# A change to a kernel

A Trainium2 kernel in Tile for eight cores. Each change is traced through the code before it is run; then its result is given, and at the end why.

## The inputs

From the reference program:

~~~python
kernel_name = 'mk_flamingo_gated_d1_seqx_r4_cf50c5'
~~~

The reference program's inputs, by name, type and shape, before any split over the cores:

~~~text
x: bfloat16 [8, 256, 512]
ctx_2048: bfloat16 [8, 256, 512]
g_xattn: bfloat16 [1]
g_ffn: bfloat16 [1]
L0_xattn_Wq: bfloat16 [512, 512]
L0_xattn_Wk: bfloat16 [128, 512]
L0_xattn_Wv: bfloat16 [128, 512]
L0_xattn_Wfc: bfloat16 [512, 512]
L0_xattn_bfc: bfloat16 [512]
L0_ffn_router_weight: bfloat16 [8, 512]
L0_ffn_sh_gate: bfloat16 [2048, 512]
L0_ffn_sh_up: bfloat16 [2048, 512]
L0_ffn_sh_down: bfloat16 [512, 2048]
L0_ffn_r_gate: bfloat16 [256, 512]
L0_ffn_r_up: bfloat16 [256, 512]
L0_ffn_r_down: bfloat16 [512, 256]
~~~

## The kernel

This version passes the check below.

~~~python
from concourse import mybir
from concourse.masks import make_identity
BF = mybir.dt.bfloat16
F32 = mybir.dt.float32
I32 = mybir.dt.int32
AF = mybir.ActivationFunctionType
OP = mybir.AluOpType
AX = mybir.AxisListType
ALL = ("core_a", "core_b", "hbm")
SHIFT = 0.3
PAD = 12
S_LO, S_HI = 1e-30, 1e30
def input_shard_spec():
    return {
        "x": (ALL, None, None),
        "ctx_2048": (ALL, None, None),
        "L0_xattn_Wfc": (ALL, None),
        "L0_ffn_sh_gate": (ALL, None),
        "L0_ffn_sh_up": (ALL, None),
        "L0_ffn_sh_down": (None, ALL),
        "L0_ffn_r_gate": (ALL, None),
        "L0_ffn_r_up": (ALL, None),
        "L0_ffn_r_down": (ALL, None),
    }
def kernel(tc, ins, outs):
    nc = tc.nc
    out = outs[0]
    from contextlib import ExitStack
    PE, ACT, DVE, POOL = mybir.EngineType.PE, mybir.EngineType.Activation, mybir.EngineType.DVE, mybir.EngineType.Pool
    with ExitStack() as ctx:
        cst = ctx.enter_context(tc.sbuf_pool(name="cst", bufs=1))
        wk = ctx.enter_context(tc.sbuf_pool(name="wk", bufs=2))
        ps = ctx.enter_context(tc.psum_pool(name="ps", bufs=1))
        def T(shape, dt, name):
            return cst.tile(shape, dt, name=name)
        def bank(tag, shape, dt=F32, bufs=1):
            return ps.tile(list(shape), dt, name=tag, tag=tag, bufs=bufs)
        SC = lambda shape=(128, 2, 512), dt=F32: bank("sc", shape, dt, bufs=2)
        GU = lambda shape=(128, 512), dt=F32: bank("gu", shape, dt, bufs=2)
        M = lambda shape=(128, 512), dt=F32: bank("m", shape, dt)
        DN = lambda shape=(128, 512), dt=F32: bank("dn", shape, dt)
        cs = lambda c: slice(c * 128, (c + 1) * 128)
        ctx.enter_context(tc.manual_schedule(engines={PE, ACT, DVE, POOL}))
        x_sb = T([128, 2, 512], BF, "x_sb")
        ctx_sb = T([128, 2, 512], BF, "ctx_sb")
        wk_sb = T([128, 512], BF, "wk_sb")
        wv_sb = T([128, 512], BF, "wv_sb")
        wq_sb = T([128, 4, 512], BF, "wq_sb")
        fc_sb = T([64, 512], BF, "fc_sb")
        g_sb = T([128, 2, 512], BF, "g_sb")
        u_sb = T([128, 2, 512], BF, "u_sb")
        d_sb = T([128, 4, 256], BF, "d_sb")
        rg_sb = T([32, 512], BF, "rg_sb")
        ru_sb = T([32, 512], BF, "ru_sb")
        rd_sb = T([64, 256], BF, "rd_sb")
        rt_sb = T([8, 512], BF, "rt_sb")
        bfc_sb = T([128, 512], BF, "bfc_sb")
        gx_sb = T([128, 2], BF, "gx_sb")
        xv = ins["x"][0].rearrange("(t p) d -> p t d", p=128)
        wqv = ins["L0_xattn_Wq"].rearrange("(b p) d -> p b d", p=128)
        gv = ins["L0_ffn_sh_gate"].rearrange("(b p) d -> p b d", p=128)
        uv = ins["L0_ffn_sh_up"].rearrange("(b p) d -> p b d", p=128)
        sp, aq = nc.sync.dma_start, nc.scalar.dma_start
        sp(out=x_sb[:, 0], in_=xv[:, 0])
        aq(out=wq_sb[:, 0:2], in_=wqv[:, 0:2])
        sp(out=wk_sb[:], in_=ins["L0_xattn_Wk"][:, :])
        aq(out=ctx_sb[:], in_=ins["ctx_2048"][0].rearrange("(t p) d -> p t d", p=128))
        sp(out=x_sb[:, 1], in_=xv[:, 1])
        sp(out=fc_sb[:], in_=ins["L0_xattn_Wfc"][:, :])
        sp(out=rg_sb[:], in_=ins["L0_ffn_r_gate"][:, :])
        sp(out=ru_sb[:], in_=ins["L0_ffn_r_up"][:, :])
        sp(out=g_sb[:, 0], in_=gv[:, 0])
        sp(out=u_sb[:, 0], in_=uv[:, 0])
        sp(out=wq_sb[:, 2:4], in_=wqv[:, 2:4])
        sp(out=wv_sb[:], in_=ins["L0_xattn_Wv"][:, :])
        sp(out=gx_sb[:, 0:1], in_=ins["g_xattn"][:].partition_broadcast(128))
        sp(out=gx_sb[:, 1:2], in_=ins["g_ffn"][:].partition_broadcast(128))
        sp(out=g_sb[:, 1], in_=gv[:, 1])
        sp(out=u_sb[:, 1], in_=uv[:, 1])
        sp(out=d_sb[:], in_=ins["L0_ffn_sh_down"].rearrange("(b p) d -> p b d", p=128))
        sp(out=rd_sb[:], in_=ins["L0_ffn_r_down"][:, :])
        sp(out=rt_sb[:], in_=ins["L0_ffn_router_weight"][:, :])
        sp(out=bfc_sb[:], in_=ins["L0_xattn_bfc"][:].partition_broadcast(128))
        wz = T([128, 512], BF, "wz")
        nc.vector.memset(wz[:].bitcast(F32), 0.0)
        mhalf = T([128, 1], F32, "mhalf")
        nc.vector.memset(mhalf[:], -0.5)
        warm = T([128, 1], F32, "warm")
        nc.scalar.activation(warm[:], mhalf[:], AF.Exp)
        ones = T([128, 128], BF, "ones")
        nc.gpsimd.memset(ones[:], 1.0)
        ident = T([128, 128], BF, "ident")
        make_identity(nc, ident[:])
        va = T([128, 2, 8, 17], BF, "va")
        nc.gpsimd.memset(va[:], 1.0)
        ak = T([128, 1], F32, "ak")
        nc.vector.tensor_reduce(ak[:], ident[:].rearrange("p (j e) -> p j e", e=32)[:, :, 0:16], axis=AX.XY, op=OP.add)
        lo = T([128, 1], F32, "lo")
        nc.vector.tensor_scalar(lo[:], ak[:], -1e38, None, op0=OP.mult)
        nk = T([128, 1], F32, "nk")
        nc.vector.tensor_scalar(nk[:], ak[:], 3 * SHIFT, -2 * SHIFT, op0=OP.mult, op1=OP.add)
        wqT = T([128, 4, 2, 4, 128], BF, "wqT")
        wkT = T([128, 4, 2, 128], BF, "wkT")
        wvT = T([128, 4, 128], BF, "wvT")
        V, A, G = nc.vector.tensor_copy, nc.scalar.copy, nc.gpsimd.tensor_copy
        def ln_stats(src, tagp):
            st = wk.tile([128, 6], F32, name=tagp + "st")
            nc.vector.bn_stats(st[:], src)
            mv = wk.tile([128, 2], F32, name=tagp + "mv")
            nc.vector.bn_aggr(mv[:], st[:])
            ve = wk.tile([128, 1], F32, name=tagp + "ve")
            nc.vector.tensor_scalar(ve[:], mv[:, 1:2], 1e-5, None, op0=OP.add)
            rs = wk.tile([128, 1], F32, name=tagp + "rs")
            nc.gpsimd.tensor_tensor(rs[:], ve[:], mhalf[:], op=OP.pow)
            return mv, rs
        def ln_apply(dst, src, mv, rs):
            nc.vector.tensor_scalar(dst, src, mv[:, 0:1], rs[:], op0=OP.subtract, op1=OP.mult)
        ctxT = T([128, 4, 256], BF, "ctxT")
        xn = T([128, 2, 512], BF, "xn")
        xnT = T([128, 2, 4, 128], BF, "xnT")
        kT = T([128, 2, 256], BF, "kT")
        qT = T([128, 2, 2, 512], BF, "qT")
        def wq_T(b, pt):
            for c in range(4):
                nc.tensor.transpose(pt[:, c, :], wq_sb[:, b, cs(c)], ident[:])
        def wq_cp(b, pt, cp):
            for jj in range(2):
                g = 2 * b + jj
                s, j = g // 4, g % 4
                cp(wqT[:, :, s, :, 32 * j:32 * j + 32].rearrange("p c h (r d) -> p c h r d", d=16),
                   pt[:, :, 64 * jj:64 * jj + 64].rearrange("p c (h o d) -> p c h o d", o=1, d=16).broadcast_to([128, 4, 4, 2, 16]))
        def T4(pt, src, cols=4):
            for c in range(cols):
                nc.tensor.transpose(pt[:, c, :], src[:, cs(c)], ident[:])
        def q_mm(s, t, pq, hhs=range(4)):
            for hh in hhs:
                for c in range(4):
                    nc.tensor.matmul(pq[:, cs(hh)], wqT[:, c, s, hh, :], xnT[:, t, c, :], start=(c == 0), stop=(c == 3))
        def q_cp(s, t, pq):
            nc.vector.tensor_scalar(qT[:, s, t, :], pq[:], 0.25, lo[:], op0=OP.mult, op1=OP.max)
        def k_mm(s, pk):
            for c in range(4):
                nc.tensor.matmul(pk[:], wkT[:, c, s, :], ctxT[:, c, :], start=(c == 0), stop=(c == 3))
        def k_cp(s, pk, act):
            km = wk.tile([128, 1], F32, name="km")
            nc.vector.tensor_reduce(km[:], pk[:], axis=AX.X, op=OP.max, apply_absolute_value=True)
            kb = wk.tile([128, 1], F32, name="kb")
            nc.vector.tensor_tensor(kb[:], km[:], nk[:], op=OP.mult)
            if act:
                nc.scalar.activation(kT[:, s, :], pk[:], AF.Identity, bias=kb[:], scale=ak[:])
            else:
                nc.vector.tensor_scalar(kT[:, s, :], pk[:], ak[:], kb[:], op0=OP.mult, op1=OP.add)
        def heat(tile_, n):
            for _ in range(n):
                nc.tensor.matmul(tile_, ones[:], wz[:, 0:tile_.shape[-1]], start=True, stop=True)
        P = [T([128, 2, 4, 4, 128], BF, f"P{s}") for s in range(2)]
        at = [T([128, 512], BF, f"at{t}") for t in range(2)]
        aT = [T([128, 4, 128], BF, f"aT{t}") for t in range(2)]
        den = T([128, 4, 16], F32, "den")
        def p2_tile(t, s, k, mT=None, hot=0):
            kt, jp = k // 2, k % 2
            sc = SC()
            heat(sc[:, 0, :], hot)
            for i in range(2):
                j = 2 * jp + i
                r = slice(32 * j, 32 * j + 32)
                nc.tensor.matmul(sc[:, i, :], kT[r, s, cs(kt)], qT[r, s, t, :], start=True, stop=(mT is None))
                if mT is not None:
                    nc.tensor.matmul(sc[:, i, :], ones[r, :], mT[r], start=False, stop=True)
            nc.scalar.activation(P[s][:, kt, 2 * jp:2 * jp + 2].rearrange("p j h q -> p (j h q)"),
                                 sc[:].rearrange("p i n -> p (i n)"), AF.Exp)
        def av(t, s):
            po = M([128, 16, 17])
            for j in range(4):
                for hh in range(4):
                    for kt in range(2):
                        nc.tensor.matmul(po[:, 4 * j + hh, :], P[s][:, kt, j, hh, :], va[:, kt, 4 * s + j, :],
                                         start=(kt == 0), stop=(kt == 1))
            rc = den[:, 2 * t + s, :].rearrange("p (h o) -> p h o", o=1)
            nc.vector.reciprocal(rc, po[:, :, 16:17])
            nc.vector.tensor_tensor(at[t][:, s * 256:(s + 1) * 256].rearrange("p (h d) -> p h d", d=16),
                                    po[:, :, 0:16], rc.broadcast_to([128, 16, 16]), op=OP.mult)
        def at_T(t, s, pool, cp):
            pa = pool([128, 2, 128], BF)
            T4(pa, at[t][:, s * 256:(s + 1) * 256], 2)
            cp(aT[t][:, 2 * s:2 * s + 2, :], pa[:])
        pA = T([128, 512], BF, "pA")
        pB = T([128, 1024], BF, "pB")
        pC = T([128, 1024], BF, "pC")
        pD = T([128, 1152], BF, "pD")
        aA = T([128, 8, 512], BF, "aA")
        aB = T([128, 8, 1024], BF, "aB")
        aC = T([128, 8, 1024], BF, "aC")
        aD = T([128, 8, 1152], BF, "aD")
        rtT = T([128, 4, 8], BF, "rtT")
        def tr(groups, cps, pool=None):
            pt = (pool or GU)([128, sum(n * len(srcs) for _, srcs, n in groups)], BF)
            o = 0
            for _, srcs, n in groups:
                for sap in srcs:
                    nc.tensor.transpose(pt[:, o:o + n], sap, ident[0:n, 0:n])
                    o += n
            o = 0
            for (dst, srcs, n), cp in zip(groups, cps):
                cp(dst, pt[:, o:o + n * len(srcs)])
                o += n * len(srcs)
        def send(a, p):
            with tc.collective(replica_groups=[list(range(8))], shared_outs=[a[:]], sems=1) as cc:
                inc = cc.remote_dma_broadcast_einops(a[:], p[:], remote_sem=cc.sems[0], repeat="R p f -> S p R f")
                cc.wait_inc(cc.sems[0], inc, acquire=[a[:]])
        C4 = lambda t_: [t_[:, cs(c)] for c in range(4)]
        cv = lambda a, o, c, n: a[:, :, o:o + c * n].rearrange("p r (c n) -> p r c n", c=c)
        fcw = cv(aA, 0, 4, 64)
        rgw, ruw = cv(aA, 256, 4, 32), cv(aA, 384, 4, 32)
        gw = [cv(aB, 0, 4, 128), cv(aC, 0, 4, 128)]
        uw = [cv(aB, 512, 4, 128), cv(aC, 512, 4, 128)]
        dw = aD[:, :, 0:1024]
        rdw = cv(aD, 1024, 2, 64)
        rgp = T([128, 2, 4, 128], BF, "rgp")
        rup = T([128, 2, 4, 128], BF, "rup")
        x1 = T([128, 2, 512], F32, "x1")
        xn2T = T([128, 2, 4, 128], BF, "xn2T")
        tg = T([128, 2], F32, "tg")
        tgh = T([128, 1], F32, "tgh")
        bt = T([128, 512], F32, "bt")
        xb = T([128, 2, 512], F32, "xb")
        def fc_mm(t, s, pf):
            for c in (2 * s, 2 * s + 1):
                nc.tensor.matmul(pf[:], aT[t][:, c, :], fcw[:, :, c, :], start=(c == 0), stop=(c == 3))
        def chain1(t, pf):
            nc.vector.scalar_tensor_tensor(x1[:, t, :], pf[:].rearrange("p r n -> p (r n)"), tg[:, 0:1], xb[:, t, :], op0=OP.mult, op1=OP.add)
            return ln_stats(x1[:, t, :], "l2")
        def chain2(t, ln):
            xn2 = wk.tile([128, 512], BF, name="xn2")
            ln_apply(xn2[:], x1[:, t, :], *ln)
            return xn2
        def chain3(t, xn2, pool):
            pa = pool([128, 4, 128], BF)
            T4(pa, xn2)
            V(xn2T[:, t], pa[:])
        ys = [T([128, 8, 512], BF, f"ys{t}") for t in range(2)]
        hs = [[T([128, 2, 128], BF, f"h{t}{k}") for k in range(9)] for t in range(2)]
        cw = [T([128, 1], F32, f"cw{t}") for t in range(2)]
        rhs = lambda t, c: xn2T[:, t, c, :]
        def router(t):
            pl = M([128, 8])
            for c in range(4):
                nc.tensor.matmul(pl[:], rhs(t, c), rtT[:, c, :], start=(c == 0), stop=(c == 3))
            top = wk.tile([128, 8], F32, name="top")
            nc.vector.max(top[:], pl[:])
            nt = wk.tile([128, 1], F32, name="nt")
            nc.vector.tensor_scalar(nt[:], top[:, 0:1], -1.0, None, op0=OP.mult)
            e2 = wk.tile([128, 2], F32, name="e2")
            sm = wk.tile([128, 1], F32, name="sm")
            nc.scalar.activation(e2[:], top[:, 0:2], AF.Exp, bias=nt[:], accum_out=sm[:])
            def rest():
                rs = wk.tile([128, 1], F32, name="rsm")
                nc.vector.reciprocal(rs[:], sm[:])
                w2 = wk.tile([128, 2], F32, name="w2")
                nc.vector.tensor_scalar(w2[:], e2[:], rs[:], None, op0=OP.mult)
                nc.vector.tensor_reduce(cw[t][:], w2[:], axis=AX.X, op=OP.add)
                nc.vector.tensor_tensor(cw[t][:], cw[t][:], tgh[:], op=OP.mult)
            return rest
        def gu(t, k, pg):
            if k == 0:
                ws = [lambda c, w=w, q=q: w[:, q, c, :] for w in (rgp, rup) for q in range(2)]
            else:
                b, rp = (k - 1) // 4, (k - 1) % 4
                ws = [lambda c, w=w[b], r=2 * rp + i: w[:, r, c, :] for w in (gw, uw) for i in range(2)]
            for n, w in enumerate(ws):
                for c in range(4):
                    nc.tensor.matmul(pg[:, n, :], w(c), rhs(t, c), start=(c == 0), stop=(c == 3))
            th = wk.tile([128, 2, 128], F32, name="th", bufs=3)
            nc.scalar.activation(th[:], pg[:, 0:2, :], AF.Tanh, scale=0.5)
            return th, pg
        def gu2(t, k, st):
            th, pg = st
            a = wk.tile([128, 2, 128], F32, name="sa", bufs=3)
            nc.vector.scalar_tensor_tensor(a[:], th[:], 1.0, pg[:, 0:2, :], op0=OP.add, op1=OP.mult)
            nc.vector.tensor_tensor(hs[t][k][:], a[:], pg[:, 2:4, :], op=OP.mult)
        x1r = [T([128, 512], F32, f"x1r{t}") for t in range(2)]
        def dn_r(t, pd):
            for q in range(2):
                nc.tensor.matmul(pd[:], hs[t][0][:, q, :], rdw[:, :, q, :], start=(q == 0), stop=(q == 1))
            nc.vector.scalar_tensor_tensor(x1r[t][:], pd[:].rearrange("p r n -> p (r n)"), cw[t][:], x1[:, t, :], op0=OP.mult, op1=OP.add)
        def dn_s(t, k, pd):
            b, rp = (k - 1) // 4, (k - 1) % 4
            for i in range(2):
                nc.tensor.matmul(pd[:], hs[t][k][:, i, :], dw[:, 2 * rp + i, b * 512:(b + 1) * 512],
                                 start=(k == 1 and i == 0), stop=(k == 8 and i == 1))
        def end(t, pd):
            y = T([128, 512], BF, f"y{t}")
            nc.vector.scalar_tensor_tensor(y[:], pd[:], tgh[:], x1r[t][:], op0=OP.mult, op1=OP.add)
            send(ys[t], y)
            nc.sync.dma_start(out=out[:, t * 128:(t + 1) * 128, :].rearrange("r p d -> p r d"), in_=ys[t][:])
        G4 = (128, 4, 128)
        B4 = ([128, 4, 128], BF)
        hot = DN()
        heat(hot[:], 7)
        ln0 = ln_stats(x_sb[:, 0, :], "l1")
        q0, q1 = GU(*B4), GU(*B4)
        wq_T(0, q0)
        wq_T(1, q1)
        wq_cp(0, q0, V)
        wq_cp(1, q1, A)
        pw = DN(*B4)
        T4(pw, wk_sb)
        ln_apply(xn[:, 0, :], x_sb[:, 0, :], *ln0)
        wkv = wkT[:].rearrange("p c s (j r d) -> p (c s j) r d", r=2, d=16)
        V(wkv, pw[:].rearrange("p c (g o d) -> p (c g) o d", o=1, d=16).broadcast_to([128, 32, 2, 16]))
        pc = SC((128, 4, 256), BF)
        for c in range(4):
            for t in range(2):
                nc.tensor.transpose(pc[:, c, cs(t)], ctx_sb[:, t, cs(c)], ident[:])
        A(ctxT[:], pc[:])
        px = M(*B4)
        T4(px, xn[:, 0, :])
        V(xnT[:, 0], px[:])
        ln1 = ln_stats(x_sb[:, 1, :], "l1")
        tr([(pA[:, 0:256], C4(fc_sb), 64), (pA[:, 256:512], C4(rg_sb) + C4(ru_sb), 32)], [A, A], SC)
        send(aA, pA)
        tr([(pB[:], C4(g_sb[:, 0]) + C4(u_sb[:, 0]), 128)], [A], M)
        send(aB, pB)
        pk = DN((128, 256))
        k_mm(0, pk)
        pq = SC((128, 512))
        q_mm(0, 0, pq)
        k_cp(0, pk, True)
        q_cp(0, 0, pq)
        q2, q3 = GU(*B4), GU(*B4)
        wq_T(2, q2)
        wq_T(3, q3)
        nc.scalar.activation(tg[:], gx_sb[:], AF.Tanh)
        nc.gpsimd.tensor_scalar(tgh[:], tg[:, 1:2], 0.5, None, op0=OP.mult)
        nc.gpsimd.tensor_scalar(bt[:], bfc_sb[:], tg[:, 0:1], None, op0=OP.mult)
        nc.gpsimd.tensor_tensor(xb[:, 0, :], x_sb[:, 0, :], bt[:], op=OP.add)
        nc.gpsimd.tensor_tensor(xb[:, 1, :], x_sb[:, 1, :], bt[:], op=OP.add)
        p2_tile(0, 0, 0, hot=4)
        p2_tile(0, 0, 1)
        wq_cp(2, q2, V)
        wq_cp(3, q3, V)
        pt = M(*B4)
        T4(pt, wv_sb)
        pk = DN((128, 256))
        k_mm(1, pk)
        V(wvT[:], pt[:])
        k_cp(1, pk, False)
        ln_apply(xn[:, 1, :], x_sb[:, 1, :], *ln1)
        p2_tile(0, 0, 2)
        pv = GU([128, 2, 128])
        for kt in range(2):
            for c in range(4):
                nc.tensor.matmul(pv[:, kt, :], ctxT[:, c, cs(kt)], wvT[:, c, :], start=(c == 0), stop=(c == 3))
        pq = M()
        q_mm(1, 0, pq, (0, 1))
        p2_tile(0, 0, 3)
        q_mm(1, 0, pq, (2, 3))
        V(va[:, :, :, 0:16], pv[:].rearrange("p k (g d) -> p k g d", d=16))
        q_cp(1, 0, pq)
        px = DN(*B4)
        T4(px, xn[:, 1, :])
        V(xnT[:, 1], px[:])
        tr([(pC[:], C4(g_sb[:, 1]) + C4(u_sb[:, 1]), 128)], [V])
        send(aC, pC)
        p2_tile(0, 1, 0)
        p2_tile(0, 1, 1)
        pq = M()
        q_mm(0, 1, pq)
        q_cp(0, 1, pq)
        p2_tile(0, 1, 2)
        av(0, 0)
        for q in range(2):
            nc.gpsimd.tensor_copy(rgp[:, q].rearrange("p c (r n) -> p r c n", r=4), rgw[:, 4 * q:4 * q + 4])
            nc.gpsimd.tensor_copy(rup[:, q].rearrange("p c (r n) -> p r c n", r=4), ruw[:, 4 * q:4 * q + 4])
        p2_tile(0, 1, 3)
        pq = DN()
        q_mm(1, 1, pq)
        at_T(0, 0, GU, V)
        q_cp(1, 1, pq)
        p2_tile(1, 0, 0)
        tr([(pD[:, 0:1024], [d_sb[:, o, cs(b)] for b in range(2) for o in range(4)], 128)], [V])
        tr([(pD[:, 1024:1152], [rd_sb[:, cs(c)] for c in range(2)], 64), (rtT[:].rearrange("p c n -> p (c n)"), C4(rt_sb), 8)], [V, V])
        p2_tile(1, 0, 1)
        av(0, 1)
        send(aD, pD)
        p2_tile(1, 0, 2)
        pf0 = DN((128, 8, 64))
        fc_mm(0, 0, pf0)
        at_T(0, 1, GU, V)
        p2_tile(1, 0, 3)
        fc_mm(0, 1, pf0)
        ln = chain1(0, pf0)
        p2_tile(1, 1, 0)
        hot = GU()
        heat(hot[:], 6)
        av(1, 0)
        p2_tile(1, 1, 1)
        xn2 = chain2(0, ln)
        p2_tile(1, 1, 2)
        hot = GU()
        heat(hot[:], 4)
        chain3(0, xn2, DN)
        at_T(1, 0, M, V)
        s0 = gu(0, 1, GU(G4))
        p2_tile(1, 1, 3)
        s1 = gu(0, 2, GU(G4))
        gu2(0, 1, s0)
        pf1 = DN((128, 8, 64))
        fc_mm(1, 0, pf1)
        gu2(0, 2, s1)
        av(1, 1)
        s0 = gu(0, 3, GU(G4))
        at_T(1, 1, M, A)
        s1 = gu(0, 4, GU(G4))
        gu2(0, 3, s0)
        fc_mm(1, 1, pf1)
        s0 = gu(0, 0, SC(G4))
        ln = chain1(1, pf1)
        gu2(0, 4, s1)
        mm = T([128, 2], F32, "mm")
        nc.vector.tensor_reduce(mm[:, 0:1], den[:], axis=AX.XY, op=OP.max)
        nc.vector.tensor_reduce(mm[:, 1:2], den[:], axis=AX.XY, op=OP.min)
        b0 = T([128, 1], F32, "b0")
        nc.vector.tensor_scalar(b0[:], mm[:, 0:1], 1.0 / S_LO, None, op0=OP.is_gt)
        bad = T([128, 1], BF, "bad")
        nc.vector.scalar_tensor_tensor(bad[:], mm[:, 1:2], 1.0 / S_HI, b0[:], op0=OP.is_lt, op1=OP.add)
        s1 = gu(0, 5, SC(G4))
        xn2 = chain2(1, ln)
        gu2(0, 0, s0)
        pb = M([1, 1])
        nc.tensor.matmul(pb[:], bad[:], ones[:, 0:1], start=True, stop=True)
        flag = T([1, 1], I32, "flag")
        V(flag[:], pb[:])
        s0 = gu(0, 6, GU(G4))
        chain3(1, xn2, M)
        gu2(0, 5, s1)
        s1 = gu(0, 7, SC(G4))
        gu2(0, 6, s0)
        fv = nc.values_load(flag[0:1, 0:1], min_val=0, max_val=256)
        s0 = gu(0, 8, GU(G4))
        rest0 = router(0)
        gu2(0, 7, s1)
        s1 = gu(1, 1, SC(G4))
        rest0()
        gu2(0, 8, s0)
        s0 = gu(1, 2, GU(G4))
        gu2(1, 1, s1)
        dn_r(0, SC((128, 8, 64)))
        gu2(1, 2, s0)
        pd0 = DN()
        for k in range(1, 9):
            dn_s(0, k, pd0)
        with tc.If(fv > 0):
            Mp = T([128, 4, 128], BF, "Mp")
            nc.vector.memset(Mp[:].bitcast(F32), 0.0)
            mTs = T([128, 4, 128], BF, "mTs")
            for t in range(2):
                for s in range(2):
                    for j in range(4):
                        r = slice(32 * j, 32 * j + 32)
                        sc = SC((128, 4, 256))
                        for hh in range(4):
                            nc.tensor.matmul(sc[:, hh, :], qT[r, s, t, cs(hh)], kT[r, s, :], start=True, stop=True)
                        mx = wk.tile([128, 4], F32, name="mx")
                        nc.vector.tensor_reduce(mx[:], sc[:], axis=AX.X, op=OP.max, negate=True)
                        V(Mp[:, :, 32 * j], mx[:])
                        nc.vector.tensor_tensor(Mp[:, :, 32 * j + 1], mx[:], Mp[:, :, 32 * j], op=OP.subtract)
                    pm = M([128, 4, 128], BF)
                    for hh in range(4):
                        nc.tensor.transpose(pm[:, hh, :], Mp[:, hh, :], ident[:])
                    V(mTs[:], pm[:])
                    for k in range(4):
                        p2_tile(t, s, k, mTs)
                    av(t, s)
                    at_T(t, s, GU, V)
                pf = GU((128, 8, 64))
                fc_mm(t, 0, pf)
                fc_mm(t, 1, pf)
                chain3(t, chain2(t, chain1(t, pf)), M)
            router(0)()
            for k in range(9):
                gu2(0, k, gu(0, k, GU(G4)))
            dn_r(0, GU((128, 8, 64)))
            for k in range(1, 9):
                dn_s(0, k, pd0)
            for k in (1, 2):
                gu2(1, k, gu(1, k, GU(G4)))
            heat(GU()[:], PAD)
        rest1 = router(1)
        s0 = gu(1, 3, SC(G4))
        end(0, pd0)
        rest1()
        s1 = gu(1, 4, GU(G4))
        gu2(1, 3, s0)
        s0 = gu(1, 5, SC(G4))
        gu2(1, 4, s1)
        pd1 = DN()
        dn_s(1, 1, pd1)
        s1 = gu(1, 6, GU(G4))
        gu2(1, 5, s0)
        dn_s(1, 2, pd1)
        dn_s(1, 3, pd1)
        s0 = gu(1, 7, SC(G4))
        gu2(1, 6, s1)
        dn_s(1, 4, pd1)
        s1 = gu(1, 8, GU(G4))
        gu2(1, 7, s0)
        dn_s(1, 5, pd1)
        s0 = gu(1, 0, SC(G4))
        gu2(1, 8, s1)
        dn_s(1, 6, pd1)
        gu2(1, 0, s0)
        dn_s(1, 7, pd1)
        dn_s(1, 8, pd1)
        dn_r(1, M((128, 8, 64)))
        end(1, pd1)
~~~

## The check

Each version is built for the chip and then run in the instruction-level simulator with its race detector on. The run must end, and the outputs must be finite and agree with the reference within bounds. A version can fail by a data race, a semaphore race, a deadlock, NaN or inf, wrong values, a read of memory that it has not written, or a refusal by the build. The simulator fills memory that was never written with NaN and refuses most reads of bytes that still belong to an earlier tile. Tile gives a tile its slot at its first write; tiles of one tag take their slots in the order in which the code first writes them, while other ready work may be reordered; a deadlock over slots is found when the kernel is built. The race detector takes semaphore waits and drains, with what follows from them, as order. Queue order serves between TensorE's matmuls and transposes, except in the row-tile case below; on another engine it does not order a compute instruction's write after an earlier compute instruction's read, whatever the distance. It also counts as data races, when nothing orders them, two engines on one PSUM bank and 32-partition quadrant, reads included; two matmuls from different row tiles of one tiling mode into one bank and quadrant; and two Pool instructions in which different Q7 cores both read or both write the same 16 partitions, the cores being counted from each operand's start partition. A wait on an engine's compute instruction covers its earlier compute instructions. Most reads of SBUF or PSUM bytes last written under another tensor's name are refused, padding included.

## Change 1, to the kernel above

~~~diff
--- before.py
+++ after.py
@@ -1,5 +1,6 @@
 from concourse import mybir
 from concourse.masks import make_identity
+from concourse.replica_groups import get_cc_xor_peer_info
 BF = mybir.dt.bfloat16
 F32 = mybir.dt.float32
 I32 = mybir.dt.int32
@@ -239,6 +240,7 @@
             T4(pa, xn2)
             V(xn2T[:, t], pa[:])
         ys = [T([128, 8, 512], BF, f"ys{t}") for t in range(2)]
+        yh = [T([128, 8, 256], BF, f"yh{i}") for i in range(2)]
         hs = [[T([128, 2, 128], BF, f"h{t}{k}") for k in range(9)] for t in range(2)]
         cw = [T([128, 1], F32, f"cw{t}") for t in range(2)]
         rhs = lambda t, c: xn2T[:, t, c, :]
@@ -288,6 +290,32 @@
             for i in range(2):
                 nc.tensor.matmul(pd[:], hs[t][k][:, i, :], dw[:, 2 * rp + i, b * 512:(b + 1) * 512],
                                  start=(k == 1 and i == 0), stop=(k == 8 and i == 1))
+        def dn_h(k, i2, pd):
+            b, rp = (k - 1) // 4, (k - 1) % 4
+            for i in range(2):
+                o = b * 512 + i2 * 256
+                nc.tensor.matmul(pd[:], hs[1][k][:, i, :], dw[:, 2 * rp + i, o:o + 256],
+                                 start=(k == 1 and i == 0), stop=(k == 8 and i == 1))
+        def end_h(pds):
+            ysrc = []
+            for i, pd in enumerate(pds):
+                y = T([128, 256], BF, f"yo{i}")
+                nc.vector.scalar_tensor_tensor(y[:], pd[:], tgh[:], x1r[1][:, i * 256:(i + 1) * 256], op0=OP.mult, op1=OP.add)
+                ysrc.append(y)
+            with tc.collective(replica_groups=[list(range(8))], shared_outs=[yh[0][:], yh[1][:]], sems=2) as cc:
+                for arm in tc.SwitchCoreId([POOL], n=128):
+                    rank = arm.logical % 8
+                    peer = get_cc_xor_peer_info(arm.logical, rank, node_id_4=arm.node_id_4)
+                    for i in range(2):
+                        cc.remote_dma(yh[i][:, rank, :], ysrc[i][:], remote_sem=cc.sems[i], pid=peer.peer_pid,
+                                      routing_id=peer.peer_routing_id, dma_engine_mask=peer.peer_dma_mask)
+                    if rank == 0:
+                        for i in range(2):
+                            n = sum(bin(get_cc_xor_peer_info(arm.logical + r, r, node_id_4=arm.node_id_4).peer_dma_mask).count("1")
+                                    for r in range(8))
+                            cc.wait_inc(cc.sems[i], n, acquire=[yh[i][:]])
+            for i in range(2):
+                nc.sync.dma_start(out=out[:, 128:256, i * 256:(i + 1) * 256].rearrange("r p d -> p r d"), in_=yh[i][:])
         def end(t, pd):
             y = T([128, 512], BF, f"y{t}")
             nc.vector.scalar_tensor_tensor(y[:], pd[:], tgh[:], x1r[t][:], op0=OP.mult, op1=OP.add)
@@ -490,27 +518,33 @@
         s0 = gu(1, 3, SC(G4))
         end(0, pd0)
         rest1()
-        s1 = gu(1, 4, GU(G4))
+        s1 = gu(1, 0, GU(G4))
         gu2(1, 3, s0)
-        s0 = gu(1, 5, SC(G4))
-        gu2(1, 4, s1)
-        pd1 = DN()
-        dn_s(1, 1, pd1)
-        s1 = gu(1, 6, GU(G4))
-        gu2(1, 5, s0)
-        dn_s(1, 2, pd1)
-        dn_s(1, 3, pd1)
-        s0 = gu(1, 7, SC(G4))
-        gu2(1, 6, s1)
-        dn_s(1, 4, pd1)
-        s1 = gu(1, 8, GU(G4))
-        gu2(1, 7, s0)
-        dn_s(1, 5, pd1)
-        s0 = gu(1, 0, SC(G4))
-        gu2(1, 8, s1)
-        dn_s(1, 6, pd1)
-        gu2(1, 0, s0)
-        dn_s(1, 7, pd1)
-        dn_s(1, 8, pd1)
+        s0 = gu(1, 4, SC(G4))
+        gu2(1, 0, s1)
+        pda = DN((128, 256))
+        dn_h(1, 0, pda)
+        s1 = gu(1, 5, GU(G4))
+        gu2(1, 4, s0)
+        dn_h(2, 0, pda)
         dn_r(1, M((128, 8, 64)))
-        end(1, pd1)
+        s0 = gu(1, 6, SC(G4))
+        gu2(1, 5, s1)
+        dn_h(3, 0, pda)
+        s1 = gu(1, 7, GU(G4))
+        gu2(1, 6, s0)
+        dn_h(4, 0, pda)
+        s0 = gu(1, 8, SC(G4))
+        gu2(1, 7, s1)
+        dn_h(5, 0, pda)
+        pdb = M((128, 256))
+        dn_h(1, 1, pdb)
+        dn_h(6, 0, pda)
+        gu2(1, 8, s0)
+        dn_h(2, 1, pdb)
+        dn_h(3, 1, pdb)
+        dn_h(7, 0, pda)
+        dn_h(8, 0, pda)
+        for k in range(4, 9):
+            dn_h(k, 1, pdb)
+        end_h([pda, pdb])
~~~

### Trace

1. The diff in order:
   - An import of `get_cc_xor_peer_info`.
   - `yh[0..1]`, two SBUF tiles of [128, 8, 256] BF from `cst`.
   - `dn_h`, a half-width version of `dn_s` for t=1, over 256 columns.
   - `end_h`: two tiles `yo0` and `yo1`, one collective with two semaphores, a Pool switch over core ids with `remote_dma`, a `wait_inc` in the rank 0 arm, and two output DMAs from `yh`.
   - The tail: `gu(1, 0)` moves ahead of `gu(1, 4)`, `dn_r(1, ...)` moves earlier, `pd1` in "dn" becomes `pda` in "dn" and `pdb` in "m", and `end(1, pd1)` becomes `end_h([pda, pdb])`.

2. Does the reordered gate/up chain read the right pair? The tail runs `s1 = gu(1, 0, GU)`, `gu2(1, 3, s0)`, `s0 = gu(1, 4, SC)`, `gu2(1, 0, s1)`, `s1 = gu(1, 5, GU)`, `gu2(1, 4, s0)`. In the middle, `s0 = gu(1, 6, SC)`, `gu2(1, 5, s1)`, `s1 = gu(1, 7, GU)`, `gu2(1, 6, s0)`. At the end, `s0 = gu(1, 8, SC)`, `gu2(1, 7, s1)`, `gu2(1, 8, s0)`. Each `gu2` receives its own pair, and at most two are live against three `th` slots. All nine `hs[1][k]` are written.

3. Is any `hs[1][k]` read before it is written? `dn_h(1)` and `dn_h(2)` use tiles filled before the conditional, or again inside it by `for k in (1, 2)`. `dn_h(3, 0)` follows `gu2(1, 3)`, `dn_h(4, 0)` follows `gu2(1, 4)`, `dn_h(5, 0)` follows `gu2(1, 5)`, and `dn_h(6, 0)` follows `gu2(1, 6)`. `dn_h(7, 0)` and `dn_h(8, 0)` follow `gu2(1, 8, s0)`. `dn_r` reads `hs[1][0]`, whose `gu2(1, 0, s1)` stands earlier. `cw[1]` comes from `rest1()`, also earlier.

4. PSUM. The tags take 2×2 banks for "sc", 2 for "gu", 1 for "m" and 1 for "dn", which makes eight. `pda` takes the "dn" slot after `end(0, pd0)` has its VectorE read of `pd0` in order. "m" is written by `pl`, then by `dn_r`'s tile, then by `pdb`. The TensorE wait for `pdb` is on `dn_r`'s VectorE read, which stands before `gu2(1, 5, s1)` on VectorE and needs no later matmul. No cycle arises.

5. Can the interleaved groups clear each other's bits? The Trainium skill's page on PSUM says a `first_mm` matmul clears the written-bits of its whole bank in the quadrants it touches. `pda` and `pdb` are in two banks, so `dn_h(1, 1, pdb)` leaves the bits of `pda` alone. Each group starts at k=1, i=0 and stops at k=8, i=1. The column offset is `b * 512 + i2 * 256`, at most 512 + 256 = 768, and the slice ends at 1024, the width of `dw`.

6. Epilogue operands. `y` is [128, 256], `pd` is [128, 256], and the slice of `x1r[1]` is 256 wide. There is one PSUM tensor input, which VectorE may take. `x1r[1]` is complete, because `dn_r` writes it before either `end_h` instruction. The new SBUF is 8 KiB for `yh` and 1 KiB for `yo`, against `y1`, which is no longer written. Growth is small.

7. Who receives the remote writes? The passing code calls `remote_dma_broadcast_einops` with `repeat="R p f -> S p R f"`, and every core waits through `cc.wait_inc(cc.sems[0], inc, acquire=[a[:]])`. In the new code an arm computes `rank = arm.logical % 8` and one `peer` with `get_cc_xor_peer_info(arm.logical, rank, ...)`. As the name says, the second argument is an xor distance. Core 0 with distance 0 gives core 0, core 3 with 3 gives core 0, and core 7 with 7 gives core 0. Each core issues exactly two transfers, one per half, with no loop over peers. All eight senders therefore address rank 0.

8. Does the wait agree? Only `if rank == 0` waits, for the sum over `r in range(8)` of the mask bits of `(arm.logical + r, r)`. Those are the eight senders of step 7, so core 0's `sems[i]` reaches n once all have landed. The two halves have separate semaphores, so one half cannot fill the other's count. The DMA page of the Trainium skill says that only the full count means all data landed, and n is the full count. Core 0's `yh[i]` has slots 0 to 7 written before the acquire releases the output DMA.

9. What do cores 1 to 7 hold in `yh`? No line writes `yh` except `cc.remote_dma(yh[i][:, rank, :], ...)`, whose destination is the peer. Under step 7 that is core 0 in every arm. There is no memset and no local copy. On core 5, for example, `yh[0]` and `yh[1]` receive nothing and nothing is waited on.

10. Is `yh` read on those cores? The last loop, `nc.sync.dma_start(out=out[:, 128:256, ...], in_=yh[i][:])`, stands outside the switch and outside `if rank == 0`. Every core runs it. On cores 1 to 7 it copies 8 × 128 rows × 256 columns per half out of never-written memory. The simulator fills such memory with NaN, so rows 128 to 255 of those cores' `out` become NaN. Rows 0 to 127 stay right, since `end(0, pd0)` still broadcasts.

11. Could this be harmless? It is harmless if the result is taken from core 0 alone. The printed lines do not say which core's output is compared. The rank 0 condition suggests that such a reading was intended, while the earlier code gave every core a full output.

12. Weighing. The compute reordering closes by steps 2 to 6, and the count on core 0 by step 8. The remaining fault is certain on every schedule: seven cores copy never-written `yh` to `out`. The `yh` bytes carry no earlier tile's name, as they come from `cst`, so NaN in an output is likelier than a refused read. A pass remains quite possible if only core 0's output counts; the riskiest access would then be core 0's read of `yh`, closed by its `wait_inc` with `acquire`. The forecast is NaN in an output.

Verdict before the run: it produces NaN or inf (chance of passing: 42 in 100).

### Result

The version read memory that it had not written, or went out of bounds.

~~~text
concourse.bass_interp.WorkerFailure: Worker process crashed during simulation: 2 (exit code 1), 3 (exit code 1), 4 (exit code 1), 6 (exit code 1), 7 (exit code 1), 8 (exit code 1)
Worker 2 raised RuntimeError: Attempt to read data for sbuf tensor yh0_195 (id: 63) accessed memory that's uninitialized
(The other workers' errors are in this exception's `raised`, and on stderr.)
~~~

## Trying a fix

Steps 9 and 10 found this fault: `yh0_195` is `yh[0]`, starved outside the addressed core, and the output DMA reads it. Six workers are listed, step 9 predicts seven cores. Every core needs all eight slots and its own wait, which `send` supplies per half.

~~~diff
--- before.py
+++ after.py
@@ -298,22 +298,8 @@
                                  start=(k == 1 and i == 0), stop=(k == 8 and i == 1))
         def end_h(pds):
-            ysrc = []
             for i, pd in enumerate(pds):
                 y = T([128, 256], BF, f"yo{i}")
                 nc.vector.scalar_tensor_tensor(y[:], pd[:], tgh[:], x1r[1][:, i * 256:(i + 1) * 256], op0=OP.mult, op1=OP.add)
-                ysrc.append(y)
-            with tc.collective(replica_groups=[list(range(8))], shared_outs=[yh[0][:], yh[1][:]], sems=2) as cc:
-                for arm in tc.SwitchCoreId([POOL], n=128):
-                    rank = arm.logical % 8
-                    peer = get_cc_xor_peer_info(arm.logical, rank, node_id_4=arm.node_id_4)
-                    for i in range(2):
-                        cc.remote_dma(yh[i][:, rank, :], ysrc[i][:], remote_sem=cc.sems[i], pid=peer.peer_pid,
-                                      routing_id=peer.peer_routing_id, dma_engine_mask=peer.peer_dma_mask)
-                    if rank == 0:
-                        for i in range(2):
-                            n = sum(bin(get_cc_xor_peer_info(arm.logical + r, r, node_id_4=arm.node_id_4).peer_dma_mask).count("1")
-                                    for r in range(8))
-                            cc.wait_inc(cc.sems[i], n, acquire=[yh[i][:]])
-            for i in range(2):
+                send(yh[i], y)
                 nc.sync.dma_start(out=out[:, 128:256, i * 256:(i + 1) * 256].rearrange("r p d -> p r d"), in_=yh[i][:])
         def end(t, pd):
~~~

Each core now receives eight slots of both `yh` tiles, and its output DMAs wait for the full count on a semaphore of that half. The broadcast form already carries `aA` to `aD` and `ys[0]`. No SBUF is added. The two column ranges of `out` are disjoint. What remains is a second fault in the reordered matmuls, which the first one could hide; steps 2 to 6 close them, so a pass is likely. Chance of passing: 90 in 100.

The patched version passed the check.

The run confirms that with `yh` filled by broadcast on every core the refusal is gone; it was not run on a chip. The patch cures the fault. It gives up the gather to rank 0 and keeps the split halves and the reordered chain. "Every core needs all eight slots" is not shown: a core that skips the read needs none, so the output DMAs could instead be kept to rank 0, which was not tried.

## Why change 1 failed

The message gives the rule: a read by `dma_start` of SBUF bytes that no instruction has written is refused, on whichever core makes it. In the first kernel `send(ys[t], y)` broadcast to every core, so each core's buffer was filled before its output DMA. On a chip, the failing version would likely copy stale bytes into those rows on the other cores while rank 0's output stays right (not run).

The trace in hindsight. The cause was found, but not the form in which it showed: the forecast of NaN in an output was wrong. Steps 9 and 10 decided it.

Step 10, "rows 128 to 255 of those cores' `out` become NaN", is false: the read was refused before those rows were stored. Step 12, "NaN in an output is likelier than a refused read", is false: a read by `dma_start` of SBUF bytes of no earlier tile is refused too when they were never written.

Step 7 rested on the helper's name, and the patched version no longer calls it, so neither its peers nor the count of step 8 was tested by the passing run.

Step 9's "nothing is waited on" is false, and so is step 8's claim that only the rank 0 arm waits. Here `wait_inc` only declares the count, and an access after the switch to a buffer in its `acquire` waits on every core for the largest count of the arms. The join pads the other cores up to it, so their output DMA is let through with `yh` unwritten.

Step 11's question of which core's output is compared stays open, since the patched version fills them all. Its "harmless if the result is taken from core 0 alone" is false all the same, and so is step 12's "A pass remains quite possible if only core 0's output counts": the refusal comes before any comparison. Steps 2 to 6 stand, as the patched version keeps that code and passes.

To carry over. When a broadcast becomes a gather to one rank, check whether the read of the destination still runs on every core, and find who writes those bytes on each core that receives nothing.
